# A change to a kernel

A Trainium2 kernel in raw Bass for eight cores. Each change is traced through the code before it is run; then its result is given, and at the end why.

## The inputs

The reference program's inputs, by name, type and shape, before any split over the cores:

~~~text
x: float32 [8, 128, 256]
ctx_2048: float32 [8, 128, 256]
mask_BxS2_bk0: bool [8, 128]
g_xattn: float32 [2]
g_ffn: float32 [2]
L0_ffn_gate_w: float32 [256, 8]
L0_ffn_gate_b: float32 [8]
L0_ffn_w1: float32 [8, 256, 1024]
L0_ffn_b1: float32 [8, 1024]
L0_ffn_w2: float32 [8, 1024, 256]
L0_ffn_b2: float32 [8, 256]
L1_ffn_gate_w: float32 [64, 256]
L1_ffn_experts_w1: float32 [64, 176, 256]
L1_ffn_experts_w2: float32 [64, 256, 176]
L1_ffn_shared_gate_up: float32 [704, 256]
L1_ffn_shared_down: float32 [256, 352]
~~~

## The kernel

This version passes the check below. Parts that the changes do not touch are left out, as marked.

~~~python
import math
import concourse.bass as bass
from concourse import mybir
from contextlib import ExitStack
F32 = mybir.dt.float32
F32R = mybir.dt.float32r
U8 = mybir.dt.uint8
ALU = mybir.AluOpType
ACT = mybir.ActivationFunctionType
AX_X = mybir.AxisListType.X
CORES = 8
P = 128
B, S, D = 8, 128, 256
KD = D // P
E0, F0, TOP0 = 8, 1024, 2
E1, I1, TOP1, SH1 = 64, 176, 6, 352
EPS = 1e-5
NEG = -1e30
LEAST_MAX, LEAST_SUM = -1e29, 1e-30
UNIT = 512
CHUNKS = UNIT // P
PER_EXPERT0 = F0 // UNIT
FIRST1 = E0 * PER_EXPERT0
UNITS = FIRST1 + E1 * I1 // UNIT
UP, DOWN = KD * UNIT, CHUNKS * D
HALVES = slice(0, CHUNKS // 2), slice(CHUNKS // 2, CHUNKS)
REP = P // E1
SH_CHUNKS = -(-SH1 // P)
SH_PAD = SH_CHUNKS * P
SH_UP, SH_DOWN = KD * 2 * SH_PAD, SH_CHUNKS * D
PAIR_SLOTS, SPLIT_SLOTS, HID_SLOTS = 12, 6, 3
X_T, CTX_T, X, MASK = 0, D, 2 * D, 3 * D
GAINS = MASK + S // 4
CTX = GAINS + 4
GATE0 = CTX + D
GATE_B = GATE0 + KD * E0
B1 = GATE_B + E0
GATE1 = B1 + FIRST1 * CHUNKS
PACK = GATE1 + KD * E1
WARM_START, WARM_SCORE0, WARM_SOFTMAX0, WARM_NORM2 = 8, 2, 5, 2
ROUTE_STEP, TURN_STEP, B2_STEP = 1, 4, 6
CATCH_UP, LEAD = 7, 2
def split_by(v):
    if v >= FIRST1:
        return v + LEAD
    return max(1, v) if v <= CATCH_UP else v + 1
def split_in(v):
    return range(split_by(v), min(split_by(v + 1), FIRST1 if v < FIRST1 else UNITS))
def place(v):
    return v if v < FIRST1 else v + 1
SHARED_PLACE = FIRST1
def ups_through(v):
    return v + 1 if v < FIRST1 else v + 3
def flamingo_kernel(nc, pack, b2, w_first, w_pairs, w_last, w_sh_up, w_sh_down, out):
    with ExitStack() as stack:
        def sb(name, shape, dt=F32):
            return stack.enter_context(nc.sbuf_tensor(name, shape, dt))
        def sem(name):
            return stack.enter_context(nc.semaphore(name))
        packed = sb("packed", [P, PACK])
        x_in_t = packed[:, X_T:CTX_T].rearrange("p (k s) -> p k s", k=KD)
        ctx_t = packed[:, CTX_T:X].rearrange("p (k m) -> p k m", k=KD)
        mask_sb = packed[:, MASK:GAINS].bitcast(U8)
        ctx_tg = sb("ctx_tg", [P, KD, S])
        ctx_sb = packed[:, CTX:GATE0]
        gate_sb = [packed[:, GATE0:GATE_B].rearrange("p (k e) -> p k e", k=KD),
                   packed[:, GATE1:PACK].rearrange("p (k e) -> p k e", k=KD)]
        gate_b = packed[:, GATE_B:B1]
        gains = packed[:, GAINS:CTX]
        b2_sb = sb("b2_sb", [E0, D])
        xs = packed[:, X:MASK]
        xn = sb("xn", [P, D])
        xr_t = sb("xr_t", [P, KD, S])
        rstd_on_all = sb("rstd_on_all", [P, S])
# ... lines 75 to 79 left out
        ctx_c = sb("ctx_c", [P, D])
        ctx_low = sb("ctx_low", [P, 1])
        xc_t = sb("xc_t", [P, KD, S])
        xt = sb("xt", [P, KD, S])
        tanh_g = sb("tanh_g", [P, 4])
        ident = sb("ident", [P, P])
        mean_of = sb("mean_of", [P, P])
        minus_half = sb("minus_half", [P, 1])
        stats = sb("stats", [P, 9])
        mean_var = sb("mean_var", [P, 2])
        mean0 = sb("mean0", [P, 1])
        rstd = sb("rstd", [P, 1])
        masked = sb("masked", [P, S])
        zeros = nc.const_aps.tensor(0.0, (P, P), F32)
        probs = sb("probs", [P, S])
        probs_t = sb("probs_t", [P, S])
        score_scale = sb("score_scale", [P, 1])
        minus_scale = sb("minus_scale", [P, 1])
        row_max = sb("row_max", [P, 1])
        neg_max = sb("neg_max", [P, 1])
        row_sum = sb("row_sum", [P, 1])
        row_inv = sb("row_inv", [P, 1])
        row_gain = sb("row_gain", [P, 1])
        row_gate = sb("row_gate", [P, 1])
        minus_mean = sb("minus_mean", [P, 1])
        score1 = sb("score1", [P, KD, D])
        logits = sb("logits", [P, E0])
        shifted = sb("shifted", [P, E0])
# ... lines 108 to 125 left out
        def bank(name):
            return stack.enter_context(nc.psum_tensor(name, [P, 512], F32))
        ps_up = [bank(f"ps_up{i}") for i in range(3)]
        ps_o = [bank(f"ps_o{i}") for i in range(2)]
        ps_a, ps_b, ps_m = bank("ps_a"), bank("ps_b"), bank("ps_m")
        ps_turn = [ps_a, ps_b]
        first_in, second_in, third_in, gate1_in, b2_in, sh_up_in, sh_down_in, stored = (
            sem(n) for n in ("first_in", "second_in", "third_in", "gate1_in", "b2_in", "sh_up_in", "sh_down_in", "stored"))
        first_up_in = sem("first_up_in")
        pair_in = [sem(f"pair_in{s}") for s in range(PAIR_SLOTS)]
        const_ready, vec, gains_ready = (sem(n) for n in ("const_ready", "vec", "gains_ready"))
        mean_done, xc_ready, var_ready, rstd_ready, xt_ready, sums_ready = (
            sem(n) for n in ("mean_done", "xc_ready", "var_ready", "rstd_ready", "xt_ready", "sums_ready"))
        xn_ready = [sem(f"xn_ready{k}") for k in range(KD)]
        x_ready, x_turned, x_kept, mean_spread, rstd_spread = (
            sem(n) for n in ("x_ready", "x_turned", "x_kept", "mean_spread", "rstd_spread"))
        x_low_ready, gate_ready, act_scaled = (
            sem(n) for n in ("x_low_ready", "gate_ready", "act_scaled"))
        ctx_mean_done, ctx_low_ready, ctx_c_ready, read0_mean, normal_ready = (
            sem(n) for n in ("ctx_mean_done", "ctx_low_ready", "ctx_c_ready", "read0_mean", "normal_ready"))
        score0_done, max_ready, scales_ready, probs_ready, probs_turned, probs_t_ready, read0_done = (
            sem(n) for n in ("score0_done", "max_ready", "scales_ready", "probs_ready", "probs_turned", "probs_t_ready", "read0_done"))
        score1_done, score1_ready, read1_done = (sem(n) for n in ("score1_done", "score1_ready", "read1_done"))
        logits_done, shifted_ready, expo_ready = (sem(n) for n in ("logits_done", "shifted_ready", "expo_ready"))
        comb_ready, comb_turned, comb0_t_ready, comb1_t_ready, b2_done = (
# ... lines 151 to 155 left out
        def up_of(v):
            return weights_sb[:, (v - 1) % PAIR_SLOTS, 0:UP].rearrange("p (k f) -> p k f", k=KD)
        def down_of(v):
            return weights_sb[:, v % PAIR_SLOTS, UP:UP + DOWN]
        block = stack.enter_context(nc.Block())
        @block.sync
        def _(sp):
            def load_pair(v):
                if v >= PAIR_SLOTS - 1:
                    sp.wait_ge(up_done, ups_through(v - PAIR_SLOTS + 1))
                if v >= PAIR_SLOTS:
                    sp.wait_ge(w_lo, v - PAIR_SLOTS + 1)
                if v < UNITS - 1:
                    sp.dma_start(weights_sb[:, v % PAIR_SLOTS], w_pairs[v]).then_inc(pair_in[v % PAIR_SLOTS], 16)
                else:
                    sp.dma_start(down_of(v), w_last).then_inc(pair_in[v % PAIR_SLOTS], 16)
            sp.dma_start(packed[:, X_T:CTX_T], pack[:, X_T:CTX_T]).then_inc(first_in, 16)
            sp.dma_start(packed[:, CTX:GATE1], pack[:, CTX:GATE1]).then_inc(third_in, 16)
            sp.dma_start(up_of(0).rearrange("p k f -> p (k f)"), w_first).then_inc(first_up_in, 16)
            for v in range(FIRST1):
                load_pair(v)
            sp.dma_start(packed[:, GATE1:PACK], pack[:, GATE1:PACK]).then_inc(gate1_in, 16)
            sp.dma_start(sh_up_sb[:].rearrange("p k f -> p (k f)"), w_sh_up).then_inc(sh_up_in, 16)
            sp.dma_start(sh_down_sb[:], w_sh_down).then_inc(sh_down_in, 16)
            for v in range(FIRST1, UNITS):
                load_pair(v)
            sp.wait_ge(x_final, 1)
            sp.dma_start(out, xs).then_inc(stored, 16)
            sp.wait_ge(stored, 16)
        @block.gpsimd
        def _(pool):
            def root(n):
                pool.wait_ge(var_ready, n + 1)
                pool.tensor_tensor(rstd[:], mean_var[:, 1:2], minus_half[:], ALU.pow).then_inc(rstd_ready, 1)
            pool.memset(ident[:], 0.0).then_inc(const_ready, 1)
            pool.wait_ge(const_ready, 1)
            pool.affine_select(out=ident[:], in_=ident[:], compare_op=ALU.not_equal, fill=1.0, base=0,
                               pattern=[[-1, P]], channel_multiplier=1).then_inc(const_ready, 1)
            pool.memset(mean_of[:], 1.0 / D).then_inc(const_ready, 1)
            pool.memset(minus_half[:], -0.5).then_inc(const_ready, 1)
            pool.memset(base_e[:], math.e).then_inc(const_ready, 1)
            pool.wait_ge(const_ready, 5)
            root(0)
            pool.wait_ge(rstd_ready, 1)
            pool.tensor_scalar(minus_scale[:], rstd[:], -float(D) ** -0.5, None, ALU.mult).then_inc(scales_ready, 1)
            pool.tensor_scalar(score_scale[:], rstd[:], float(D) ** -0.5, None, ALU.mult).then_inc(scales_ready, 1)
            root(1)
            pool.wait_ge(shifted_ready, 1)
            pool.tensor_tensor(pext[0][:, 0:E0], base_e[:], shifted[:], ALU.pow).then_inc(expo_ready, 1)
            root(2)
            root(3)
        @block.tensor
        def _(pe):
            def keep_warm(times):
                for _ in range(times):
                    nc.tensor.matmul(ps_up[2][:, 0:P], zeros, zeros, start=True, stop=True)
            def spread_deviation(n):
                pe.wait_ge(rstd_ready, n + 1)
                nc.tensor.transpose(ps_b[:, 0:S], rstd[:].broadcast_to([P, P]), ident[:]).then_inc(rstd_spread, 1)
            def first_use(layer, k):
                pe.wait_ge(xt_ready, KD * layer + k + 1)
            def free_bank(task):
                if task - 3 == SHARED_PLACE + 1:
                    pe.wait_ge(scaled, 1)
                elif task >= 3:
                    pe.wait_ge(act_done, task - 2 if task - 3 <= SHARED_PLACE else task - 3)
                return ps_up[task % 3]
            def up(v):
                task = ups_through(v) - 1
                dst = free_bank(task)
                if v == 0:
                    pe.wait_ge(first_up_in, 16)
                else:
                    pe.wait_ge(pair_in[(v - 1) % PAIR_SLOTS], 16 * ((v - 1) // PAIR_SLOTS + 1))
                for c in range(CHUNKS):
                    for k in range(KD):
                        if v == 0 and c == 0:
                            pe.wait_ge(x_kept, k + 1)
                        if v == 1 and c == 0:
                            first_use(0, k)
                        m = nc.tensor.matmul(dst[:, c * S:(c + 1) * S], up_of(v)[:, k, c * P:(c + 1) * P],
                                             (xr_t if v == 0 else xt)[:, k, :], start=k == 0, stop=k == KD - 1)
                    if v == 0 and c == 1:
                        spread_deviation(1)
                m.then_inc(up_done, 1)
            def up_shared_part(part):
                pe.wait_ge(sh_up_in, 16)
                dst = free_bank(SHARED_PLACE + part)
                for c in range(SH_CHUNKS):
                    for k in range(KD):
                        first = part * SH_PAD + c * P
                        m = nc.tensor.matmul(dst[:, c * S:(c + 1) * S], sh_up_sb[:, k, first:first + P],
                                             xc_t[:, k, :], start=k == 0, stop=k == KD - 1)
                m.then_inc(up_done, 1)
            def down_together(at, v, dst, start, stop):
                pe.wait_ge(w_lo, v + 1)
                pe.wait_ge(hid_lo_done, at + 1)
# ... lines 253 to 261 left out
                m.then_inc(down_done, 1)
            def multiply_down(at, chunks, weights, dst, start, stop):
                pe.wait_ge(hid_lo_done, at + 1)
                for c in range(chunks):
                    hi, lo = hid_hi[:, at % HID_SLOTS, c, :], hid_lo[:, at % HID_SLOTS, c, :]
                    cols = slice(c * D, (c + 1) * D)
                    nc.tensor.matmul(dst[:].rearrange("p (h d) -> p h d", h=2), hi, weights[:, :, cols],
                                     start=start and c == 0, stop=False)
                    m = nc.tensor.matmul(dst[:, D:2 * D], lo, weights[:, 0, cols], start=False,
                                         stop=stop and c == chunks - 1)
                m.then_inc(down_done, 1)
            def down0(v):
                expert, part = divmod(v, PER_EXPERT0)
                if part == 0 and expert >= 2:
                    pe.wait_ge(added, expert - 1)
                down_together(v, v, ps_o[expert % 2][:, 0:D], part == 0, part == PER_EXPERT0 - 1)
            def down_shared():
                pe.wait_ge(sh_lo, 1)
                multiply_down(SHARED_PLACE, SH_CHUNKS, sh_split[:], ps_o[0], True, False)
            def down1(v):
                pe.wait_ge(w_lo, v + 1)
                multiply_down(place(v), CHUNKS, split[:, v % SPLIT_SLOTS], ps_o[0], False, v == UNITS - 2)
            def gather_turned(k):
                for h in range(KD):
                    m = nc.tensor.matmul(ps_up[0][:, h * S:(h + 1) * S], score1[:, k, h * P:(h + 1) * P],
                                         ctx_tg[:, k, :], start=False, stop=k == KD - 1 and h == KD - 1)
                return m
            def gate(layer):
                dst = (ps_m[:, 0:E0], ps_o[1][:, D:D + E1])[layer]
                for k in range(KD):
                    m = nc.tensor.matmul(dst, (xt, xc_t)[layer][:, k, :], gate_sb[layer][:, k, :], start=k == 0,
                                         stop=k == KD - 1)
                m.then_inc(logits_done, 1)
            keep_warm(WARM_START)
            pe.wait_ge(const_ready, 3)
            pe.wait_ge(first_in, 16)
            for k in range(KD):
                m = nc.tensor.matmul(ps_a[:, 0:S], mean_of[:], x_in_t[:, k, :], start=k == 0, stop=k == KD - 1)
            m.then_inc(mean_done, 1)
            keep_warm(WARM_SCORE0)
            pe.wait_ge(second_in, 16)
            pe.wait_ge(xc_ready, 1)
            for k in range(KD):
                m = nc.tensor.matmul(ps_o[0][:, 0:S], xc_t[:, k, :], ctx_t[:, k, :], start=k == 0, stop=k == KD - 1)
            m.then_inc(score0_done, 1)
            for k in range(KD):
                m = nc.tensor.matmul(ps_m[:, 0:1], ctx_t[:, k, :], mean_of[:, 0:1], start=k == 0, stop=k == KD - 1)
            m.then_inc(ctx_mean_done, 1)
            keep_warm(WARM_SOFTMAX0)
            pe.wait_ge(probs_ready, 1)
            nc.tensor.transpose(ps_b[:, 0:S], probs[:], ident[:]).then_inc(probs_turned, 1)
            pe.wait_ge(probs_t_ready, 1)
            pe.wait_ge(ctx_c_ready, 1)
            for k in range(KD):
                nc.tensor.matmul((ps_o[1], ps_a)[k][:, 0:P], probs_t[:], ctx_c[:, k * P:(k + 1) * P], start=True,
                                 stop=True).then_inc(read0_done, 1)
            nc.tensor.matmul(ps_m[:, 0:1], probs_t[:], ctx_low[:], start=True, stop=True).then_inc(read0_mean, 1)
            for k in range(KD):
                pe.wait_ge(x_ready, k + 1)
                nc.tensor.transpose(ps_up[k][:, 0:S], xn[:, k * P:(k + 1) * P], ident[:]).then_inc(x_turned, 1)
            up(0)
            up(1)
            gate(0)
            for v in range(2, FIRST1):
                up(v)
                if v == TURN_STEP:
                    pe.wait_ge(comb_ready, 1)
                    nc.tensor.transpose(ps_m[0:E0, 0:S], comb0[:], ident[:]).then_inc(comb_turned, 1)
                if v == B2_STEP:
                    pe.wait_ge(b2_in, 16)
                    pe.wait_ge(comb0_t_ready, 1)
                    nc.tensor.matmul(ps_a[:, 0:D], comb0_t[:], b2_sb[:], start=True, stop=True).then_inc(b2_done, 1)
                down0(v - 2)
            down0(FIRST1 - 2)
            down0(FIRST1 - 1)
            pe.wait_ge(added, E0)
            nc.tensor.matmul(ps_m[:, 0:D], ident[:], xs, start=True, stop=False)
            for h in range(KD):
                nc.tensor.matmul(ps_up[0][:, h * S:(h + 1) * S], xs[:, h * P:(h + 1) * P], ident[:], start=h == 0,
                                 stop=False)
            pe.wait_ge(var_ready, 3)
            nc.tensor.matmul(ps_o[0][:, 0:S], mean_var[:, 0:1].broadcast_to([P, P]), ident[:], start=True, stop=False)
            keep_warm(WARM_NORM2)
            for k in range(KD):
                pe.wait_ge(xn_ready[k], 1)
                nc.tensor.matmul(ps_turn[k][:, 0:D], xn[:, k * P:(k + 1) * P], ctx_sb, start=True, stop=True
                                 ).then_inc(score1_done, 1)
            pe.wait_ge(ctx_tg_ready, 1)
            pe.wait_ge(score1_ready, 1)
            gather_turned(0)
            for k in range(KD):
                pe.wait_ge(sums_ready, k + 1)
                m = nc.tensor.matmul(ps_o[0][:, 0:S], score_sum[:, k:k + 1].broadcast_to([P, P]),
                                     ctx_tg_mean[:, k, :], start=False, stop=k == KD - 1)
            m.then_inc(mean_spread, 1)
            pe.wait_ge(score1_ready, KD)
            gather_turned(1).then_inc(x_turned, 1)
            for k in range(KD):
                m = nc.tensor.matmul(ps_m[:, 0:D], ctx_tg[:, k, :], score1[:, k, :], start=False, stop=k == KD - 1)
            m.then_inc(read1_done, 1)
            pe.wait_ge(xc_ready, 2)
            pe.wait_ge(gate1_in, 16)
            gate(1)
            up_shared_part(0)
# ... lines 366 to 382 left out
        def _(act):
            def upper_weights(v):
                act.wait_ge(pair_in[v % PAIR_SLOTS], 16 * (v // PAIR_SLOTS + 1))
                if v >= SPLIT_SLOTS:
                    act.wait_ge(down_done, place(v - SPLIT_SLOTS) + 1)
                nc.scalar.activation(split[:, v % SPLIT_SLOTS, 0, :], down_of(v), ACT.Copy
                                     ).then_inc(w_hi, 1)
            def upper_shared():
                act.wait_ge(sh_down_in, 16)
                nc.scalar.activation(sh_split[:, 0, :], sh_down_sb[:], ACT.Copy).then_inc(sh_hi, 1)
            def upper_hidden(at, chunks):
                act.wait_ge(scaled, at - SHARED_PLACE + 1)
                act.wait_ge(down_done, at - HID_SLOTS + 1)
                nc.scalar.activation(hid_hi[:, at % HID_SLOTS, 0:chunks, :], hid[:, at % 2, 0:chunks, :], ACT.Copy
                                     ).then_inc(hid_hi_done, 1)
            def gelu(v):
                if v == 0:
                    act.wait_ge(normal_ready, 1)
                act.wait_ge(up_done, ups_through(v))
                if v >= 2:
                    act.wait_ge(hid_lo_done, v - 1)
                for c in range(CHUNKS):
                    col = B1 + v * CHUNKS + c
                    src = act_sb[:, 0, c, :] if v == 0 else ps_up[v % 3][:, c * S:(c + 1) * S]
                    m = nc.scalar.activation(hid[:, v % 2, c, :], src, ACT.Gelu_apprx_tanh, bias=packed[:, col:col + 1])
                m.then_inc(act_done, 1)
            def silu(at, task, chunks):
                act.wait_ge(up_done, task + 1)
                if at >= SHARED_PLACE + 2:
                    act.wait_ge(scaled, at - SHARED_PLACE - 1)
                src = ps_up[task % 3][:, 0:chunks * S]
                if at == SHARED_PLACE:
                    act.wait_ge(gate_ready, 1)
                    src = gate_half[:].rearrange("p c s -> p (c s)")
                nc.scalar.activation(act_sb[:, at % 2, 0:chunks, :].rearrange("p c s -> p (c s)"), src, ACT.Silu
                                     ).then_inc(act_done, 1)
            act.dma_start(packed[:, CTX_T:CTX], pack[:, CTX_T:CTX]).then_inc(second_in, 16)
            act.dma_start(b2_sb[:], b2).then_inc(b2_in, 16)
            nc.scalar.preload_act_table(ACT.Exp)
            act.wait_ge(second_in, 16)
            nc.scalar.activation(tanh_g[:], gains, ACT.Tanh).then_inc(gains_ready, 1)
            act.wait_ge(ctx_mean_done, 1)
            nc.scalar.activation(ctx_low[:], ps_m[:, 0:1], ACT.Copy, scale=-1.0).then_inc(ctx_low_ready, 1)
            act.wait_ge(max_ready, 1)
            act.wait_ge(scales_ready, 2)
            nc.scalar.activation(probs[:], masked[:], ACT.Exp, bias=neg_max[:], scale=score_scale[:]
                                 ).then_inc(probs_ready, 1)
            act.wait_ge(ctx_low_ready, 1)
            act.wait_ge(third_in, 16)
            nc.scalar.activation(ctx_c[:], ctx_sb, ACT.Identity, bias=ctx_low[:]).then_inc(ctx_c_ready, 1)
            act.wait_ge(probs_turned, 1)
            nc.scalar.activation(probs_t[:], ps_b[:, 0:S], ACT.Copy).then_inc(probs_t_ready, 1)
            nc.scalar.preload_act_table(ACT.Gelu_apprx_tanh)
            for k in range(KD):
                act.wait_ge(x_turned, k + 1)
                nc.scalar.activation(xr_t[:, k, :], ps_up[k][:, 0:S], ACT.Copy).then_inc(x_kept, 1)
            upper_weights(0)
            for v in range(FIRST1):
                gelu(v)
                if v == TURN_STEP:
                    act.wait_ge(comb_turned, 1)
                    nc.scalar.activation(comb0_t[:], ps_m[0:E0, 0:S], ACT.Copy).then_inc(comb0_t_ready, 1)
                for u in split_in(v):
                    upper_weights(u)
# ... lines 447 to 449 left out
            act.wait_ge(x_low_ready, 1)
            act.wait_ge(rstd_ready, 3)
            nc.scalar.activation(xn[:, P:D], x_low[:, P:D], ACT.Copy, scale=rstd[:]).then_inc(xn_ready[1], 1)
            for k in range(KD):
                act.wait_ge(score1_done, k + 1)
# ... lines 455 to 457 left out
            for u in range(FIRST1 + 1, FIRST1 + LEAD):
                upper_weights(u)
            act.wait_ge(var_ready, 4)
            nc.scalar.activation(xs, ps_m[:, 0:D], ACT.Copy).then_inc(x_saved, 1)
            act.wait_ge(shifted_ready, 2)
            nc.scalar.activation(pext[1][:, 0:E1], ps_o[1][:, D:D + E1], ACT.Exp, bias=neg_max[:], scale=rstd[:]
# ... lines 464 to 484 left out
        def _(dve):
            count = [0]
            def link(ins):
                count[0] += 1
                ins.then_inc(vec, 1)
                dve.wait_ge(vec, count[0])
            def count_in(ins):
                count[0] += 1
                ins.then_inc(vec, 1)
            def statistics(x):
                link(nc.vector.bn_stats(stats[:, 0:6], x))
                nc.vector.bn_aggr(mean_var[:], stats[:]).then_inc(var_ready, 1)
            def lower_weights(v):
                dve.wait_ge(w_hi, v + 1)
                slot = v % SPLIT_SLOTS
                nc.vector.tensor_tensor(split[:, slot, 1, :], down_of(v),
                                        split[:, slot, 0, :].bitcast(F32), ALU.subtract).then_inc(w_lo, 1)
            def lower_shared():
                dve.wait_ge(sh_hi, 1)
                nc.vector.tensor_tensor(sh_split[:, 1, :], sh_down_sb[:], sh_split[:, 0, :].bitcast(F32),
                                        ALU.subtract).then_inc(sh_lo, 1)
            def lower_hidden(at, chunks):
                slot = at % HID_SLOTS
                nc.vector.tensor_tensor(hid_lo[:, slot, 0:chunks, :], hid[:, at % 2, 0:chunks, :],
                                        hid_hi[:, slot, 0:chunks, :].bitcast(F32), ALU.subtract
                                        ).then_inc(hid_lo_done, 1)
            def split_hidden0(v):
                dve.wait_ge(act_done, v + 1)
                if v >= HID_SLOTS:
                    dve.wait_ge(down_done, v - HID_SLOTS + 1)
                link(nc.vector.tensor_copy(hid_hi[:, v % HID_SLOTS], hid[:, v % 2]))
                lower_hidden(v, CHUNKS)
            def shift0():
                dve.wait_ge(logits_done, 1)
                link(nc.vector.tensor_tensor(logits[:], ps_m[:, 0:E0], gate_b, ALU.add))
                link(nc.vector.tensor_reduce(row_max[:], logits[:], AX_X, ALU.max))
                nc.vector.tensor_scalar(shifted[:], logits[:], row_max[:], None, ALU.subtract
                                        ).then_inc(shifted_ready, 1)
            def shift1():
                dve.wait_ge(logits_done, 2)
                link(nc.vector.tensor_reduce(row_max[:], ps_o[1][:, D:D + E1], AX_X, ALU.max))
                dve.wait_ge(rstd_ready, 4)
                nc.vector.tensor_scalar(neg_max[:], row_max[:], -1.0, rstd[:], ALU.mult, ALU.mult
                                        ).then_inc(shifted_ready, 1)
            def choose(layer):
                n, top = ((E0, TOP0), (E1, TOP1))[layer]
                dve.wait_ge(expo_ready, layer + 1)
                link(nc.vector.max(top8[:], pext[layer][:]))
                count_in(nc.vector.tensor_reduce(row_sum[:], top8[:, 0:top], AX_X, ALU.add))
                link(nc.vector.memset(top8[:, top:8], -1.0))
                count_in(nc.vector.match_replace(prep[layer][:], top8[:], pext[layer][:], 0.0))
                link(nc.vector.reciprocal(row_inv[:], row_sum[:]))
                if layer == 0:
                    count_in(nc.vector.tensor_tensor(row_inv[:], row_inv[:], tanh_g[:, 2:3], ALU.mult))
                link(nc.vector.tensor_tensor(chosen[:, 0:n], pext[layer][:, 0:n], prep[layer][:, 0:n], ALU.subtract))
            def route0():
                choose(0)
                nc.vector.tensor_scalar(comb0[:], chosen[:, 0:E0], row_inv[:], None, ALU.mult
                                        ).then_inc(comb_ready, 1)
            def route1():
                choose(1)
                nc.vector.tensor_scalar(comb1[:], chosen[:].unsqueeze(2).broadcast_to([P, E1, REP]), row_inv[:], None,
                                        ALU.mult).then_inc(comb_ready, 1)
            def add_expert(e):
                dve.wait_ge(down_done, PER_EXPERT0 * (e + 1))
                nc.vector.scalar_tensor_tensor(xs, ps_o[e % 2][:, 0:D], comb0[:, e:e + 1], xs, ALU.mult, ALU.add
                                               ).then_inc(added, 1)
                dve.wait_ge(added, e + 1)
            def scale(v):
                at = place(v)
                dve.wait_ge(act_done, at + 1)
                if at >= SHARED_PLACE + 2:
                    dve.wait_ge(hid_hi_done, at - SHARED_PLACE - 1)
                dve.wait_ge(hid_lo_done, at - 1)
                nc.vector.tensor_tensor(hid[:, at % 2], act_sb[:, at % 2],
                                        comb1_t[:].unsqueeze(1).broadcast_to([P, CHUNKS, S]), ALU.mult
                                        ).then_inc(scaled, 1)
            def lower_hidden1(at, chunks):
                dve.wait_ge(hid_hi_done, at - SHARED_PLACE + 1)
                lower_hidden(at, chunks)
            nc.vector.memset(masked[:], NEG)
            nc.vector.memset(pext[0][:], -1.0)
            nc.vector.memset(stats[:, 6:8], 0.0)
            nc.vector.memset(stats[:, 8:9], D * EPS)
            link(nc.vector.memset(pext[1][:], -1.0))
            dve.wait_ge(first_in, 16)
            dve.wait_ge(mean_done, 1)
            nc.vector.tensor_tensor(xc_t[:], x_in_t, ps_a[:, 0:S].unsqueeze(1).broadcast_to([P, KD, S]), ALU.subtract
                                    ).then_inc(xc_ready, 1)
            dve.wait_ge(second_in, 16)
            statistics(xs)
            dve.wait_ge(score0_done, 1)
            link(nc.vector.copy_predicated(masked[:], mask_sb, ps_o[0][:, 0:S]))
            link(nc.vector.tensor_reduce(row_max[:], masked[:], AX_X, ALU.max))
            dve.wait_ge(scales_ready, 1)
            nc.vector.tensor_scalar(neg_max[:], row_max[:], LEAST_MAX, minus_scale[:], ALU.max, ALU.mult
                                    ).then_inc(max_ready, 1)
            dve.wait_ge(gains_ready, 1)
            count_in(nc.vector.tensor_scalar(row_gate[:], row_max[:], NEG, tanh_g[:, 0:1], ALU.is_gt, ALU.mult))
            count_in(nc.vector.tensor_scalar(xn[:], xs, mean_var[:, 0:1], None, ALU.subtract))
            count_in(nc.vector.tensor_copy(mean0[:], mean_var[:, 0:1]))
            dve.wait_ge(probs_ready, 1)
            link(nc.vector.tensor_reduce(row_sum[:], probs[:], AX_X, ALU.add))
            link(nc.vector.tensor_scalar(row_sum[:], row_sum[:], LEAST_SUM, None, ALU.max))
            link(nc.vector.reciprocal(row_inv[:], row_sum[:]))
            link(nc.vector.tensor_tensor(row_gain[:], row_inv[:], row_gate[:], ALU.mult))
            for k in range(KD):
                half = slice(k * P, (k + 1) * P)
                dve.wait_ge(read0_done, k + 1)
                nc.vector.scalar_tensor_tensor(xn[:, half], (ps_o[1], ps_a)[k][:, 0:P], row_gain[:], xn[:, half],
                                               ALU.mult, ALU.add).then_inc(x_ready, 1)
            dve.wait_ge(x_ready, KD)
            statistics(xn[:])
            dve.wait_ge(read0_mean, 1)
            link(nc.vector.scalar_tensor_tensor(minus_mean[:], ps_m[:, 0:1], row_gain[:], mean0[:], ALU.mult,
                                                ALU.subtract))
            count_in(nc.vector.tensor_scalar(xs, xn[:], minus_mean[:], None, ALU.subtract))
            dve.wait_ge(x_kept, KD)
            dve.wait_ge(rstd_spread, 1)
            for k in range(KD):
                nc.vector.tensor_tensor(xt[:, k, :], xr_t[:, k, :], ps_b[:, 0:S], ALU.mult).then_inc(xt_ready, 1)
            link(nc.vector.tensor_copy(rstd_on_all[:], ps_b[:, 0:S]))
            dve.wait_ge(up_done, 1)
            nc.vector.tensor_tensor(act_sb[:, 0], ps_up[0][:].rearrange("p (c s) -> p c s", c=CHUNKS),
                                    rstd_on_all[:].unsqueeze(1).broadcast_to([P, CHUNKS, S]), ALU.mult
                                    ).then_inc(normal_ready, 1)
            lower_weights(0)
            shift0()
# ... lines 613 to 629 left out
            statistics(xs)
            dve.wait_ge(var_ready, 3)
            nc.vector.tensor_scalar(x_low[:], xs, mean_var[:, 0:1], None, ALU.subtract).then_inc(x_low_ready, 1)
            dve.wait_ge(x_low_ready, 1)
            dve.wait_ge(rstd_ready, 3)
            nc.vector.tensor_scalar(xn[:, 0:P], x_low[:, 0:P], rstd[:], None, ALU.mult).then_inc(xn_ready[0], 1)
            lower_weights(FIRST1)
            for k in range(KD):
                dve.wait_ge(score1_ready, k + 1)
                nc.vector.tensor_reduce(score_sum[:, k:k + 1], score1[:, k, :], AX_X, ALU.add).then_inc(sums_ready, 1)
            dve.wait_ge(mean_spread, 1)
            link(nc.vector.tensor_copy(mean_on_all[:], ps_o[0][:, 0:S]))
# ... lines 642 to 697 left out
def kernel(**inputs):
# ... lines 699 to 702 left out
    def up_units(cols, width):
        return cols.reshape(KD, P, -1, width).transpose(2, 1, 0, 3).reshape(-1, P, KD * width)
    def down_units(rows, n):
        return rows.reshape(-1, n, P, D).transpose(0, 2, 1, 3).reshape(-1, P, n * D)
    def by_chunk(rows):
        return rows.reshape(E1, I1 // REP, REP, D).transpose(1, 0, 2, 3).reshape(E1 * I1, D)
# ... lines 709 to 716 left out
    w_sh_down = down_units(np.concatenate([a["L1_ffn_shared_down"].T, gap]), SH_CHUNKS)[0]
    def by_feature(cols):
        return cols.reshape(KD, P, -1).transpose(1, 0, 2).reshape(P, -1)
    def on_all(row):
        return np.repeat(row[None], P, axis=0)
    gains = np.concatenate([a["g_xattn"], a["g_ffn"]])
# ... lines 723 to 725 left out
    for core in range(CORES):
        x, ctx = a["x"][core], a["ctx_2048"][core]
        mask = on_all(a["mask_BxS2_bk0"][core].astype(np.uint8)).view(np.float32)
        own = {
            "pack": np.concatenate([by_feature(x.T), by_feature(ctx.T), x, mask, on_all(gains), ctx,
                                    by_feature(a["L0_ffn_gate_w"]), on_all(a["L0_ffn_gate_b"]),
                                    a["L0_ffn_b1"].reshape(-1, P).T, by_feature(a["L1_ffn_gate_w"].T)], axis=1),
        }
        maps.append({f"in_{k}": np.ascontiguousarray(v) for k, v in {**own, **shared}.items()})
    nc = bacc.Bacc("TRN2", target_bir_lowering=False, num_devices=1)
    args = {n: nc.dram_tensor(n, v.shape, mybir.dt.from_np(v.dtype), kind="ExternalInput").ap()
            for n, v in maps[0].items()}
    out = nc.dram_tensor("out_x", (S, D), F32, kind="ExternalOutput").ap()
# ... lines 739 to 743 left out
~~~

## The check

Each version is built for the chip and then run in the instruction-level simulator with its race detector on. The run must end, and the outputs must be finite and agree with the reference within bounds. A version can fail by a data race, a semaphore race, a deadlock, NaN or inf, wrong values, a read of memory that it has not written, or a refusal by the build. The simulator fills memory that was never written with NaN and refuses most reads of bytes that still belong to an earlier tile.

## Change 1, to the kernel above

~~~diff
--- before.py
+++ after.py
@@ -29,15 +29,14 @@
 SH_PAD = SH_CHUNKS * P
 SH_UP, SH_DOWN = KD * 2 * SH_PAD, SH_CHUNKS * D
 PAIR_SLOTS, SPLIT_SLOTS, HID_SLOTS = 12, 6, 3
-X_T, CTX_T, X, MASK = 0, D, 2 * D, 3 * D
+X_T, CTX_T, MASK = 0, D, 2 * D
 GAINS = MASK + S // 4
-CTX = GAINS + 4
-GATE0 = CTX + D
+GATE0 = GAINS + 4
 GATE_B = GATE0 + KD * E0
 B1 = GATE_B + E0
 GATE1 = B1 + FIRST1 * CHUNKS
 PACK = GATE1 + KD * E1
-WARM_START, WARM_SCORE0, WARM_SOFTMAX0, WARM_NORM2 = 8, 2, 5, 2
+WARM_START, WARM_SOFTMAX0, WARM_NORM2 = 8, 1, 2
 ROUTE_STEP, TURN_STEP, B2_STEP = 1, 4, 6
 CATCH_UP, LEAD = 7, 2
 def split_by(v):
@@ -59,16 +58,17 @@
             return stack.enter_context(nc.semaphore(name))
         packed = sb("packed", [P, PACK])
         x_in_t = packed[:, X_T:CTX_T].rearrange("p (k s) -> p k s", k=KD)
-        ctx_t = packed[:, CTX_T:X].rearrange("p (k m) -> p k m", k=KD)
+        ctx_t = packed[:, CTX_T:MASK].rearrange("p (k m) -> p k m", k=KD)
         mask_sb = packed[:, MASK:GAINS].bitcast(U8)
         ctx_tg = sb("ctx_tg", [P, KD, S])
-        ctx_sb = packed[:, CTX:GATE0]
+        ctx_rows = sb("ctx_rows", [P, D])
         gate_sb = [packed[:, GATE0:GATE_B].rearrange("p (k e) -> p k e", k=KD),
                    packed[:, GATE1:PACK].rearrange("p (k e) -> p k e", k=KD)]
         gate_b = packed[:, GATE_B:B1]
-        gains = packed[:, GAINS:CTX]
+        gains = packed[:, GAINS:GATE0]
         b2_sb = sb("b2_sb", [E0, D])
-        xs = packed[:, X:MASK]
+        x_rows = sb("x_rows", [P, D])
+        xs = x_rows[:]
         xn = sb("xn", [P, D])
         xr_t = sb("xr_t", [P, KD, S])
         rstd_on_all = sb("rstd_on_all", [P, S])
@@ -87,21 +87,19 @@
         minus_half = sb("minus_half", [P, 1])
         stats = sb("stats", [P, 9])
         mean_var = sb("mean_var", [P, 2])
-        mean0 = sb("mean0", [P, 1])
         rstd = sb("rstd", [P, 1])
-        masked = sb("masked", [P, S])
+        masked = sb("masked", [P, S + 1])
         zeros = nc.const_aps.tensor(0.0, (P, P), F32)
-        probs = sb("probs", [P, S])
+        probs = sb("probs", [P, S + 1])
         probs_t = sb("probs_t", [P, S])
+        probs_g = sb("probs_g", [P, S])
         score_scale = sb("score_scale", [P, 1])
-        minus_scale = sb("minus_scale", [P, 1])
         row_max = sb("row_max", [P, 1])
         neg_max = sb("neg_max", [P, 1])
         row_sum = sb("row_sum", [P, 1])
         row_inv = sb("row_inv", [P, 1])
         row_gain = sb("row_gain", [P, 1])
         row_gate = sb("row_gate", [P, 1])
-        minus_mean = sb("minus_mean", [P, 1])
         score1 = sb("score1", [P, KD, D])
         logits = sb("logits", [P, E0])
         shifted = sb("shifted", [P, E0])
@@ -129,22 +127,24 @@
         ps_o = [bank(f"ps_o{i}") for i in range(2)]
         ps_a, ps_b, ps_m = bank("ps_a"), bank("ps_b"), bank("ps_m")
         ps_turn = [ps_a, ps_b]
-        first_in, second_in, third_in, gate1_in, b2_in, sh_up_in, sh_down_in, stored = (
-            sem(n) for n in ("first_in", "second_in", "third_in", "gate1_in", "b2_in", "sh_up_in", "sh_down_in", "stored"))
+        first_in, second_in, gate1_in, b2_in, sh_up_in, sh_down_in, stored = (
+            sem(n) for n in ("first_in", "second_in", "gate1_in", "b2_in", "sh_up_in", "sh_down_in", "stored"))
         first_up_in = sem("first_up_in")
         pair_in = [sem(f"pair_in{s}") for s in range(PAIR_SLOTS)]
         const_ready, vec, gains_ready = (sem(n) for n in ("const_ready", "vec", "gains_ready"))
         mean_done, xc_ready, var_ready, rstd_ready, xt_ready, sums_ready = (
             sem(n) for n in ("mean_done", "xc_ready", "var_ready", "rstd_ready", "xt_ready", "sums_ready"))
         xn_ready = [sem(f"xn_ready{k}") for k in range(KD)]
-        x_ready, x_turned, x_kept, mean_spread, rstd_spread = (
-            sem(n) for n in ("x_ready", "x_turned", "x_kept", "mean_spread", "rstd_spread"))
+        rows_turned, ctx_turned, ctx_rows_ready, gain_ready, gain_spread, probs_g_ready = (
+            sem(n) for n in ("rows_turned", "ctx_turned", "ctx_rows_ready", "gain_ready", "gain_spread", "probs_g_ready"))
+        x_turned, x_kept, mean_spread, rstd_spread = (
+            sem(n) for n in ("x_turned", "x_kept", "mean_spread", "rstd_spread"))
         x_low_ready, gate_ready, act_scaled = (
             sem(n) for n in ("x_low_ready", "gate_ready", "act_scaled"))
-        ctx_mean_done, ctx_low_ready, ctx_c_ready, read0_mean, normal_ready = (
-            sem(n) for n in ("ctx_mean_done", "ctx_low_ready", "ctx_c_ready", "read0_mean", "normal_ready"))
-        score0_done, max_ready, scales_ready, probs_ready, probs_turned, probs_t_ready, read0_done = (
-            sem(n) for n in ("score0_done", "max_ready", "scales_ready", "probs_ready", "probs_turned", "probs_t_ready", "read0_done"))
+        ctx_mean_done, ctx_low_ready, ctx_c_ready, normal_ready = (
+            sem(n) for n in ("ctx_mean_done", "ctx_low_ready", "ctx_c_ready", "normal_ready"))
+        score0_done, max_ready, scale_ready, probs_ready, probs_turned, probs_t_ready, read0_done = (
+            sem(n) for n in ("score0_done", "max_ready", "scale_ready", "probs_ready", "probs_turned", "probs_t_ready", "read0_done"))
         score1_done, score1_ready, read1_done = (sem(n) for n in ("score1_done", "score1_ready", "read1_done"))
         logits_done, shifted_ready, expo_ready = (sem(n) for n in ("logits_done", "shifted_ready", "expo_ready"))
         comb_ready, comb_turned, comb0_t_ready, comb1_t_ready, b2_done = (
@@ -170,7 +170,6 @@
                 else:
                     sp.dma_start(down_of(v), w_last).then_inc(pair_in[v % PAIR_SLOTS], 16)
             sp.dma_start(packed[:, X_T:CTX_T], pack[:, X_T:CTX_T]).then_inc(first_in, 16)
-            sp.dma_start(packed[:, CTX:GATE1], pack[:, CTX:GATE1]).then_inc(third_in, 16)
             sp.dma_start(up_of(0).rearrange("p k f -> p (k f)"), w_first).then_inc(first_up_in, 16)
             for v in range(FIRST1):
                 load_pair(v)
@@ -197,8 +196,7 @@
             pool.wait_ge(const_ready, 5)
             root(0)
             pool.wait_ge(rstd_ready, 1)
-            pool.tensor_scalar(minus_scale[:], rstd[:], -float(D) ** -0.5, None, ALU.mult).then_inc(scales_ready, 1)
-            pool.tensor_scalar(score_scale[:], rstd[:], float(D) ** -0.5, None, ALU.mult).then_inc(scales_ready, 1)
+            pool.tensor_scalar(score_scale[:], rstd[:], float(D) ** -0.5, None, ALU.mult).then_inc(scale_ready, 1)
             root(1)
             pool.wait_ge(shifted_ready, 1)
             pool.tensor_tensor(pext[0][:, 0:E0], base_e[:], shifted[:], ALU.pow).then_inc(expo_ready, 1)
@@ -235,9 +233,14 @@
                             first_use(0, k)
                         m = nc.tensor.matmul(dst[:, c * S:(c + 1) * S], up_of(v)[:, k, c * P:(c + 1) * P],
                                              (xr_t if v == 0 else xt)[:, k, :], start=k == 0, stop=k == KD - 1)
-                    if v == 0 and c == 1:
-                        spread_deviation(1)
+                    if v == 0 and c == 0:
+                        pe.wait_ge(ctx_rows_ready, 1)
+                        nc.tensor.matmul(ps_o[1][:, 0:D], probs_g[:], ctx_rows[:], start=False, stop=True
+                                         ).then_inc(read0_done, 1)
                 m.then_inc(up_done, 1)
+                if v == 0:
+                    gate(0)
+                    spread_deviation(1)
             def up_shared_part(part):
                 pe.wait_ge(sh_up_in, 16)
                 dst = free_bank(SHARED_PLACE + part)
@@ -289,7 +292,7 @@
             def gate(layer):
                 dst = (ps_m[:, 0:E0], ps_o[1][:, D:D + E1])[layer]
                 for k in range(KD):
-                    m = nc.tensor.matmul(dst, (xt, xc_t)[layer][:, k, :], gate_sb[layer][:, k, :], start=k == 0,
+                    m = nc.tensor.matmul(dst, (xr_t, xc_t)[layer][:, k, :], gate_sb[layer][:, k, :], start=k == 0,
                                          stop=k == KD - 1)
                 m.then_inc(logits_done, 1)
             keep_warm(WARM_START)
@@ -298,7 +301,10 @@
             for k in range(KD):
                 m = nc.tensor.matmul(ps_a[:, 0:S], mean_of[:], x_in_t[:, k, :], start=k == 0, stop=k == KD - 1)
             m.then_inc(mean_done, 1)
-            keep_warm(WARM_SCORE0)
+            for k in range(KD):
+                m = nc.tensor.matmul(ps_o[1][:, k * P:(k + 1) * P], x_in_t[:, k, :], ident[:], start=k == 0,
+                                     stop=k == KD - 1)
+            m.then_inc(rows_turned, 1)
             pe.wait_ge(second_in, 16)
             pe.wait_ge(xc_ready, 1)
             for k in range(KD):
@@ -307,21 +313,28 @@
             for k in range(KD):
                 m = nc.tensor.matmul(ps_m[:, 0:1], ctx_t[:, k, :], mean_of[:, 0:1], start=k == 0, stop=k == KD - 1)
             m.then_inc(ctx_mean_done, 1)
+            for k in range(KD):
+                m = nc.tensor.matmul(ps_a[:, k * P:(k + 1) * P], ctx_t[:, k, :], ident[:], start=k == 0,
+                                     stop=k == KD - 1)
+            m.then_inc(ctx_turned, 1)
+            for k in range(KD):
+                nc.tensor.matmul(ps_up[k][:, 0:S], ident[:], xc_t[:, k, :], start=True, stop=False)
+            pe.wait_ge(var_ready, 1)
+            for k in range(KD):
+                nc.tensor.matmul(ps_o[1][:, k * P:(k + 1) * P], x_in_t[:, k, :], ident[:], start=k == 0, stop=False)
             keep_warm(WARM_SOFTMAX0)
             pe.wait_ge(probs_ready, 1)
-            nc.tensor.transpose(ps_b[:, 0:S], probs[:], ident[:]).then_inc(probs_turned, 1)
-            pe.wait_ge(probs_t_ready, 1)
+            nc.tensor.transpose(ps_b[:, 0:S], probs[:, 0:S], ident[:]).then_inc(probs_turned, 1)
+            pe.wait_ge(gain_ready, 1)
+            pe.wait_ge(ctx_low_ready, 1)
+            nc.tensor.transpose(ps_m[:, 0:S], row_gain[:].broadcast_to([P, P]), ident[:]).then_inc(gain_spread, 1)
+            pe.wait_ge(probs_g_ready, 1)
             pe.wait_ge(ctx_c_ready, 1)
             for k in range(KD):
-                nc.tensor.matmul((ps_o[1], ps_a)[k][:, 0:P], probs_t[:], ctx_c[:, k * P:(k + 1) * P], start=True,
-                                 stop=True).then_inc(read0_done, 1)
-            nc.tensor.matmul(ps_m[:, 0:1], probs_t[:], ctx_low[:], start=True, stop=True).then_inc(read0_mean, 1)
-            for k in range(KD):
-                pe.wait_ge(x_ready, k + 1)
-                nc.tensor.transpose(ps_up[k][:, 0:S], xn[:, k * P:(k + 1) * P], ident[:]).then_inc(x_turned, 1)
+                nc.tensor.matmul(ps_up[k][:, 0:S], ctx_c[:, k * P:(k + 1) * P], probs_g[:], start=False, stop=True
+                                 ).then_inc(x_turned, 1)
             up(0)
             up(1)
-            gate(0)
             for v in range(2, FIRST1):
                 up(v)
                 if v == TURN_STEP:
@@ -344,7 +357,7 @@
             keep_warm(WARM_NORM2)
             for k in range(KD):
                 pe.wait_ge(xn_ready[k], 1)
-                nc.tensor.matmul(ps_turn[k][:, 0:D], xn[:, k * P:(k + 1) * P], ctx_sb, start=True, stop=True
+                nc.tensor.matmul(ps_turn[k][:, 0:D], xn[:, k * P:(k + 1) * P], ctx_rows[:], start=True, stop=True
                                  ).then_inc(score1_done, 1)
             pe.wait_ge(ctx_tg_ready, 1)
             pe.wait_ge(score1_ready, 1)
@@ -416,26 +429,26 @@
                     src = gate_half[:].rearrange("p c s -> p (c s)")
                 nc.scalar.activation(act_sb[:, at % 2, 0:chunks, :].rearrange("p c s -> p (c s)"), src, ACT.Silu
                                      ).then_inc(act_done, 1)
-            act.dma_start(packed[:, CTX_T:CTX], pack[:, CTX_T:CTX]).then_inc(second_in, 16)
+            act.dma_start(packed[:, CTX_T:GATE1], pack[:, CTX_T:GATE1]).then_inc(second_in, 16)
             act.dma_start(b2_sb[:], b2).then_inc(b2_in, 16)
             nc.scalar.preload_act_table(ACT.Exp)
             act.wait_ge(second_in, 16)
             nc.scalar.activation(tanh_g[:], gains, ACT.Tanh).then_inc(gains_ready, 1)
             act.wait_ge(ctx_mean_done, 1)
             nc.scalar.activation(ctx_low[:], ps_m[:, 0:1], ACT.Copy, scale=-1.0).then_inc(ctx_low_ready, 1)
+            act.wait_ge(ctx_low_ready, 1)
+            act.wait_ge(ctx_turned, 1)
+            nc.scalar.activation(ctx_c[:], ps_a[:, 0:D], ACT.Identity, bias=ctx_low[:]).then_inc(ctx_c_ready, 1)
             act.wait_ge(max_ready, 1)
-            act.wait_ge(scales_ready, 2)
-            nc.scalar.activation(probs[:], masked[:], ACT.Exp, bias=neg_max[:], scale=score_scale[:]
+            act.wait_ge(scale_ready, 1)
+            nc.scalar.activation(probs[:, 0:S], masked[:, 0:S], ACT.Exp, bias=neg_max[:], scale=score_scale[:]
                                  ).then_inc(probs_ready, 1)
-            act.wait_ge(ctx_low_ready, 1)
-            act.wait_ge(third_in, 16)
-            nc.scalar.activation(ctx_c[:], ctx_sb, ACT.Identity, bias=ctx_low[:]).then_inc(ctx_c_ready, 1)
             act.wait_ge(probs_turned, 1)
             nc.scalar.activation(probs_t[:], ps_b[:, 0:S], ACT.Copy).then_inc(probs_t_ready, 1)
-            nc.scalar.preload_act_table(ACT.Gelu_apprx_tanh)
             for k in range(KD):
                 act.wait_ge(x_turned, k + 1)
                 nc.scalar.activation(xr_t[:, k, :], ps_up[k][:, 0:S], ACT.Copy).then_inc(x_kept, 1)
+            nc.scalar.preload_act_table(ACT.Gelu_apprx_tanh)
             upper_weights(0)
             for v in range(FIRST1):
                 gelu(v)
@@ -516,7 +529,8 @@
                 lower_hidden(v, CHUNKS)
             def shift0():
                 dve.wait_ge(logits_done, 1)
-                link(nc.vector.tensor_tensor(logits[:], ps_m[:, 0:E0], gate_b, ALU.add))
+                dve.wait_ge(rstd_ready, 2)
+                link(nc.vector.scalar_tensor_tensor(logits[:], ps_m[:, 0:E0], rstd[:], gate_b, ALU.mult, ALU.add))
                 link(nc.vector.tensor_reduce(row_max[:], logits[:], AX_X, ALU.max))
                 nc.vector.tensor_scalar(shifted[:], logits[:], row_max[:], None, ALU.subtract
                                         ).then_inc(shifted_ready, 1)
@@ -562,7 +576,9 @@
             def lower_hidden1(at, chunks):
                 dve.wait_ge(hid_hi_done, at - SHARED_PLACE + 1)
                 lower_hidden(at, chunks)
-            nc.vector.memset(masked[:], NEG)
+            nc.vector.memset(masked[:, 0:S], NEG)
+            nc.vector.memset(masked[:, S:S + 1], LEAST_MAX)
+            nc.vector.memset(probs[:, S:S + 1], LEAST_SUM)
             nc.vector.memset(pext[0][:], -1.0)
             nc.vector.memset(stats[:, 6:8], 0.0)
             nc.vector.memset(stats[:, 8:9], D * EPS)
@@ -571,34 +587,29 @@
             dve.wait_ge(mean_done, 1)
             nc.vector.tensor_tensor(xc_t[:], x_in_t, ps_a[:, 0:S].unsqueeze(1).broadcast_to([P, KD, S]), ALU.subtract
                                     ).then_inc(xc_ready, 1)
+            dve.wait_ge(rows_turned, 1)
+            statistics(ps_o[1][:, 0:D])
             dve.wait_ge(second_in, 16)
-            statistics(xs)
             dve.wait_ge(score0_done, 1)
-            link(nc.vector.copy_predicated(masked[:], mask_sb, ps_o[0][:, 0:S]))
+            link(nc.vector.copy_predicated(masked[:, 0:S], mask_sb, ps_o[0][:, 0:S]))
             link(nc.vector.tensor_reduce(row_max[:], masked[:], AX_X, ALU.max))
-            dve.wait_ge(scales_ready, 1)
-            nc.vector.tensor_scalar(neg_max[:], row_max[:], LEAST_MAX, minus_scale[:], ALU.max, ALU.mult
-                                    ).then_inc(max_ready, 1)
+            dve.wait_ge(rstd_ready, 1)
+            nc.vector.scalar_tensor_tensor(neg_max[:], row_max[:], -float(D) ** -0.5, rstd[:], ALU.mult, ALU.mult
+                                           ).then_inc(max_ready, 1)
             dve.wait_ge(gains_ready, 1)
-            count_in(nc.vector.tensor_scalar(row_gate[:], row_max[:], NEG, tanh_g[:, 0:1], ALU.is_gt, ALU.mult))
-            count_in(nc.vector.tensor_scalar(xn[:], xs, mean_var[:, 0:1], None, ALU.subtract))
-            count_in(nc.vector.tensor_copy(mean0[:], mean_var[:, 0:1]))
+            count_in(nc.vector.tensor_scalar(row_gate[:], row_max[:], LEAST_MAX, tanh_g[:, 0:1], ALU.is_gt, ALU.mult))
+            dve.wait_ge(ctx_c_ready, 1)
+            nc.vector.tensor_copy(ctx_rows[:], ps_a[:, 0:D]).then_inc(ctx_rows_ready, 1)
             dve.wait_ge(probs_ready, 1)
             link(nc.vector.tensor_reduce(row_sum[:], probs[:], AX_X, ALU.add))
-            link(nc.vector.tensor_scalar(row_sum[:], row_sum[:], LEAST_SUM, None, ALU.max))
             link(nc.vector.reciprocal(row_inv[:], row_sum[:]))
-            link(nc.vector.tensor_tensor(row_gain[:], row_inv[:], row_gate[:], ALU.mult))
-            for k in range(KD):
-                half = slice(k * P, (k + 1) * P)
-                dve.wait_ge(read0_done, k + 1)
-                nc.vector.scalar_tensor_tensor(xn[:, half], (ps_o[1], ps_a)[k][:, 0:P], row_gain[:], xn[:, half],
-                                               ALU.mult, ALU.add).then_inc(x_ready, 1)
-            dve.wait_ge(x_ready, KD)
-            statistics(xn[:])
-            dve.wait_ge(read0_mean, 1)
-            link(nc.vector.scalar_tensor_tensor(minus_mean[:], ps_m[:, 0:1], row_gain[:], mean0[:], ALU.mult,
-                                                ALU.subtract))
-            count_in(nc.vector.tensor_scalar(xs, xn[:], minus_mean[:], None, ALU.subtract))
+            nc.vector.tensor_tensor(row_gain[:], row_inv[:], row_gate[:], ALU.mult).then_inc(gain_ready, 1)
+            dve.wait_ge(probs_t_ready, 1)
+            dve.wait_ge(gain_spread, 1)
+            nc.vector.tensor_tensor(probs_g[:], probs_t[:], ps_m[:, 0:S], ALU.mult).then_inc(probs_g_ready, 1)
+            dve.wait_ge(read0_done, 1)
+            statistics(ps_o[1][:, 0:D])
+            count_in(nc.vector.tensor_copy(xs, ps_o[1][:, 0:D]))
             dve.wait_ge(x_kept, KD)
             dve.wait_ge(rstd_spread, 1)
             for k in range(KD):
@@ -727,7 +738,7 @@
         x, ctx = a["x"][core], a["ctx_2048"][core]
         mask = on_all(a["mask_BxS2_bk0"][core].astype(np.uint8)).view(np.float32)
         own = {
-            "pack": np.concatenate([by_feature(x.T), by_feature(ctx.T), x, mask, on_all(gains), ctx,
+            "pack": np.concatenate([by_feature(x.T), by_feature(ctx.T), mask, on_all(gains),
                                     by_feature(a["L0_ffn_gate_w"]), on_all(a["L0_ffn_gate_b"]),
                                     a["L0_ffn_b1"].reshape(-1, P).T, by_feature(a["L1_ffn_gate_w"].T)], axis=1),
         }
~~~

### Trace

1. Hunks in order.
- Packing: X and CTX leave `packed`; MASK=512, GAINS=544, GATE0=548, GATE_B=564, B1=572, GATE1=636, PACK=764.
- Tiles: new `ctx_rows`, `x_rows`, `probs_g`; `masked` and `probs` gain a column; `mean0`, `minus_scale`, `minus_mean` go.
- Semaphores: `third_in`, `x_ready`, `read0_mean` go, `scales_ready` becomes `scale_ready`, six are new.
- SP: the third load goes. Pool: one scale instead of two.
- PE `up(0)`: the read0 matmul goes into `ps_o[1]` after c=0; `gate(0)` (now on `xr_t`) and `spread_deviation(1)` follow.
- PE start: x turned into `ps_o[1]`, ctx into `ps_a`, `xc_t` seeded into `ps_up[0..1]`, x seeded again in `ps_o[1]`, gain spread in `ps_m`, centred read into `ps_up[k]`.
- ACT: wider second load, `ctx_c` from `ps_a`, Gelu preload later.
- DVE: logits scaled by `rstd`, floor columns, new softmax, `probs_g`, statistics from PSUM, `xs` copy. Host packing follows.

2. Do the offsets agree with the host? Widths 256, 256, 32, 4, 16, 8, 64, 128 give starts 0, 256, 512, 544, 548, 564, 572, 636 and end 764. `packed[:, CTX_T:GATE1]` brings ctx, mask, gains, gate weights, gate bias and b1 under `second_in`. PE waits for it before score0 (so before `gate(0)`), ACT before tanh (so before the Gelu biases), DVE before `copy_predicated` and `gate_b`. The removed `third_in` has no printed waiter left.

3. `ps_o[1]`, first use. `start=k == 0` on columns 0:128, then a start=False matmul on 128:256. The Trainium skill's PSUM page says first_mm clears the written bits of the whole bank, so the second overwrites: x in row form. `ident` needs const_ready 2 and PE waits for 3, counted by one FIFO engine. DVE waits `rows_turned` and `bn_stats` is linked before `bn_aggr` raises `var_ready`; PE rewrites the bank only after `pe.wait_ge(var_ready, 1)`. No collision.

4. `ps_o[1]`, second use. The x seed sets the bits on 0:256 with stop=False. Does anything clear that bank before the start=False read0 matmul? In between PE writes `ps_up[2]` (warm), `ps_b`, `ps_m`, `ps_up[0]`, `ps_up[1]`; none is `ps_o[1]`. Result: x[s,d] + sum over m of probs_g[m,s]·ctx[m,d], the uncentred residual that `xs` formerly rebuilt through `minus_mean`.

5. `ps_a`. Old content is the mean, read by DVE for `xc_t`; PE passes `xc_ready` before turning ctx there. ACT reads `ps_a` after `ctx_turned`; DVE reads the same bank only after `ctx_c_ready`, so the two readers never meet. The bias `ctx_low` has its own wait, `act.wait_ge(ctx_low_ready, 1)`. The next printed writer is the b2 matmul, behind `comb0_t_ready`, which descends from later DVE work.

6. `ps_m`. ctx mean in column 0 is read by ACT; PE waits `ctx_low_ready` before the gain transpose. DVE reads it for `probs_g`; PE waits `probs_g_ready` well before `gate(0)` writes columns 0:8. Closed.

7. `ps_b`. PE no longer waits `probs_t_ready`. Could `spread_deviation(1)` overwrite it during ACT's read? DVE waits `probs_t_ready` before `probs_g`, and PE waits `probs_g_ready`; the order is transitive.

8. `ps_up[0..1]`. Seed ident.T@xc_t with start=True, stop=False; then ctx_c[m,d]·probs_g[m,s] is added with start=False. Warm matmuls clear only bank `ps_up[2]`. This is x minus its mean plus gain times centred read: the former transposed `xn`. ACT copies to `xr_t`; `up(0)` rewrites `ps_up[0]` only after x_kept 1, then waits 2 for k=1. `up(1)` writes `ps_up[1]` after that.

9. Cycle? `up(0)` c=0 issues read0 → DVE statistics → var_ready 2 → Pool `root(1)` → rstd_ready 2 → spread at the end of `up(0)` → DVE `xt` → `up(1)`. Nothing before read0 needs anything after it: `ctx_rows` needs `ctx_c`, which needs only `ctx_turned` and `ctx_low`. On ACT, `ctx_c` precedes the `max_ready` wait, and DVE raises max_ready before waiting for `ctx_c_ready`. DVE's wait for probs_ready is met by PE-independent work. No loop. `m` is not rebound by the read0 matmul, so `up_done` stays on the last matmul.

10. `rstd` and `mean_var` reuse. DVE's `neg_max` reads `rstd` of root(0); root(1) waits var_ready 2, which follows max_ready → probs → probs_g → read0, so the read is finished. The second `bn_aggr` overwrites `mean_var` after DVE's `rstd_ready, 1` wait, so root(0) has read. `shift0` waits rstd_ready 2; root(2) waits var_ready 3, issued after its linked operations.

11. Values. `masked[:, S]` = -1e29 makes the row maximum at least that; neg_max = -row_max·rstd/16, matching `score_scale`. A fully masked row: exponent near -9e29·scale, so zeros, sum 1e-30, inverse 1e30 finite, gate `is_gt` LEAST_MAX = 0, gain 0. Otherwise 1e-30 vanishes. `score_scale` alone remains, and ACT waits `scale_ready` 1. Logits: (xr·W)·rstd + b equals xt·W + b.

12. Uninitialised bytes? Column S of both tiles is memset by DVE before the linked memset; ACT fills probs 0:S before `probs_ready`. `x_rows` is first written by the copy of `ps_o[1]`; `xn` has no printed early reader left and is rewritten in layer 1. `ctx_rows` is written before read0 and score1.

13. Does `down0(2)` overwrite `ps_o[1]` under the `xs` copy? The copy counts in `vec`; the following `link(... rstd_on_all ...)` waits past it, and DVE then leads to hid_lo_done 3. `down_together` prints that wait. `row_gate` is likewise covered by the linked reduce.

14. Operands. `probs_g`: SBUF times one PSUM input. `shift0`: PSUM data, SBUF pointer, SBUF tensor. `neg_max`: two SBUF inputs, both from partition 0. Reads of 256 fp32 fit one bank. SBUF growth is about 0.5 KiB, as the two row tiles leave `packed`.

15. The left-out lines may name removed tiles; the printed lines show no such use. The riskiest access is the start=False read0 matmul onto the x seed in `ps_o[1]`, with the statistics read before the seed; `pe.wait_ge(var_ready, 1)` and the absence of any other write to that bank close it. A pass is forecast.

Verdict before the run: it passes the check (chance of passing: 86 in 100).

### Result

The version passed the check. It also gave the right result on a Trainium2 chip.

## Why change 1 passed

A near version failed with a data race:

~~~text
PsumBankConflict: PSUM bank conflict (core 0): Activation READ(ps_a) and the earlier DVE READ(ps_a) both use PSUM bank 5, partitions 0-31, and nothing orders them: the earlier instruction is DVE instruction #15 and engine Activation is only synchronized with DVE instructions through #8.
Prior Instruction I-1527 : DVE TensorCopy wait:S[ctx_turned]>=1 out=[dt.float32@ctx_rows_set:[[256, 128], [1, 256]]] in=[dt.float32@ps_a_set:[[512, 128], [1, 256]]]  update:S[ctx_rows_ready]++1
[cut]
~~~

From that version to this one:

~~~diff
--- before.py
+++ after.py
@@ -37,5 +37,5 @@
 GATE1 = B1 + FIRST1 * CHUNKS
 PACK = GATE1 + KD * E1
-WARM_START, WARM_SOFTMAX0, WARM_NORM2 = 8, 2, 2
+WARM_START, WARM_SOFTMAX0, WARM_NORM2 = 8, 1, 2
 ROUTE_STEP, TURN_STEP, B2_STEP = 1, 4, 6
 CATCH_UP, LEAD = 7, 2
@@ -320,4 +320,7 @@
             for k in range(KD):
                 nc.tensor.matmul(ps_up[k][:, 0:S], ident[:], xc_t[:, k, :], start=True, stop=False)
+            pe.wait_ge(var_ready, 1)
+            for k in range(KD):
+                nc.tensor.matmul(ps_o[1][:, k * P:(k + 1) * P], x_in_t[:, k, :], ident[:], start=k == 0, stop=False)
             keep_warm(WARM_SOFTMAX0)
             pe.wait_ge(probs_ready, 1)
@@ -596,5 +599,5 @@
             dve.wait_ge(gains_ready, 1)
             count_in(nc.vector.tensor_scalar(row_gate[:], row_max[:], LEAST_MAX, tanh_g[:, 0:1], ALU.is_gt, ALU.mult))
-            dve.wait_ge(ctx_turned, 1)
+            dve.wait_ge(ctx_c_ready, 1)
             nc.vector.tensor_copy(ctx_rows[:], ps_a[:, 0:D]).then_inc(ctx_rows_ready, 1)
             dve.wait_ge(probs_ready, 1)
~~~

The near version broke at bank `ps_a`, where the turned context now has two readers. ACT reads it for `ctx_c` and DVE reads it for `ctx_rows`. The Trainium skill's PSUM page counts two engines on one bank and quadrant as a collision, reads against reads included, and the message applies the same rule.

In the near version DVE's copy waited for `ctx_turned`, the semaphore ACT also waits for. Once PE raised it, both reads were free to run together. The message names that pair: the DVE TensorCopy into `ctx_rows`, with `wait:S[ctx_turned]>=1`, against an Activation READ of `ps_a`. It adds that ACT was synchronized with DVE only through #8, while the copy is #15.

Here the line is `dve.wait_ge(ctx_c_ready, 1)`. ACT's `activation(ctx_c[:], ps_a[:, 0:D], ...)` raises that semaphore on completion, so the copy starts after ACT's read. No cycle arises: ACT issues this activation ahead of its `max_ready` wait, and it needs only `ctx_low` and `ctx_turned`.

In the kernel before the change ACT took the context from `ctx_sb` in SBUF, so `ps_a` had no such pair. The other two hunks, one warm matmul fewer and the second x seed in `ps_o[1]`, put no order between the two readers of `ps_a`. The pass on the chip is reported; no chip run of the near version is shown.

The trace in hindsight. The forecast was right. Step 5 decided it: "DVE reads the same bank only after `ctx_c_ready`, so the two readers never meet" is exactly the order the near version lacked.

Step 9 is false where it says "DVE's wait for probs_ready is met by PE-independent work". `probs_ready` needs `max_ready`, which DVE raises after `score0_done`, a PE increment, and `scale_ready` descends from PE's `rows_turned`. Those matmuls are issued ahead of `pe.wait_ge(probs_ready, 1)`, so no cycle follows.

Step 1 is false where it calls ACT's second load wider. It carried columns 256 to 804, which is 548, and now carries 256 to 636, which is 380; it gains the gate weights, gate bias and b1 but loses the x rows. Nothing in the verdict rests on this.

Step 15 ranks the read0 matmul into `ps_o[1]` as the riskiest access; the near version's message is about `ps_a`. Step 15's doubt about left-out lines naming removed tiles is settled by the build and run.

To carry over. When a change makes a second engine read a PSUM bank and quadrant that another engine already reads, check that one reader is ordered after the other reader's completion, directly or through a chain of waits, not merely after the matmul that filled the bank.
